# A change to a kernel

A Trainium2 kernel in raw Bass. Each change is traced through the code before it is run; then its result is given, and at the end why.

## The inputs

From the reference program:

~~~python
kernel_name = 'mk_conv_seq_d1_conv_nchw16_r2_d6abf6'
~~~

The reference program's inputs, by name, type and shape:

~~~text
x: float32 [8, 16, 56, 56]
L0_conv_f_ana: float32 [9, 1, 9, 9]
L0_conv_f_syn: float32 [1, 9, 9, 9]
L0_conv_ln1g: float32 [2, 160]
L0_conv_ln1b: float32 [2, 160]
L0_conv_qkvw: float32 [2, 160, 480]
L0_conv_qkvb: float32 [2, 480]
L0_conv_projw: float32 [2, 160, 160]
L0_conv_projb: float32 [2, 160]
L0_conv_rpb: float32 [2, 169, 5]
L0_conv_ln2g: float32 [2, 160]
L0_conv_ln2b: float32 [2, 160]
L0_conv_w1: float32 [2, 160, 640]
L0_conv_b1: float32 [2, 640]
L0_conv_w2: float32 [2, 640, 160]
L0_conv_b2: float32 [2, 160]
L0_conv_linw: float32 [160, 144]
L0_conv_linb: float32 [144]
L0_conv_convw: float32 [16, 160, 1, 1]
L0_conv_convb: float32 [16]
~~~

## The kernel

This version passes the check below. Parts that the changes do not touch are left out, as marked.

~~~python
from contextlib import ExitStack
import concourse.bass as bass
from concourse import mybir
F32 = mybir.dt.float32
F32R = mybir.dt.float32r
ALU = mybir.AluOpType
ACT = mybir.ActivationFunctionType
AX = mybir.AxisListType
B, C, H, W = 8, 16, 56, 56
K, FS, WIN = 9, 9, 7
DIM = K * C + C
HEADS, HD = 5, 32
MLP = 4 * DIM
SHIFT = WIN // 2
EPS = 1e-5
LO, REST = 128, DIM - 128
CR = 3 * REST
CK = CR + 2
TT = 2 * W
NT = H // 2
SR = 2 * WIN
ST = SR // 2
SN = SR * W
SPI = H // SR
NS = B * SPI
HALF = [(0, 4), (4, 3)]
WT = WIN * WIN
WP = 64
QP = WP + WT
GK = 2 * WT
NG = W // (2 * WIN)
VW = HD + 1
SLOT = [0, 1, 3, 4, 2]
SX = HEADS * WT
OC = 256
ZN = 2 * 8 * WP
# ... lines 37 to 42 stand in the diff
ROW0 = (0, 8)
PART = (8 * PR, 7 * PR)
OXN = (K + 1) * WIN
# ... lines 46 to 49 left out
HP = H + SHIFT
YW = W + SHIFT
RB, XW = 4, 32
NB4 = H // RB
XO = W // 2
NP = RB * XO
TB = K * XO
TA = 2 * RB + FS - 2
# ... lines 58 to 62 left out
def view(t, p0, n, off, dims):
    row = t.shape[-1]
    return bass.AP(tensor=t, offset=p0 * row + off, ap=[[row, n]] + [list(d) for d in dims])
def dram(t, off, dims):
    return bass.AP(tensor=t, offset=off, ap=[list(d) for d in dims])
def reach(engine, sem, value):
    if isinstance(value, int) and value <= 0:
        return
    engine.wait_ge(sem, value)
class Ring:
    def __init__(self, uses, banks, readers):
        self.uses, self.banks = uses, banks
        self.at = {u: n for n, u in enumerate(uses)}
        self.weight = [readers.get(u, 1) for u in uses]
    def slot(self, use):
        return self.at[use] % self.banks
    def filled(self, use):
        return self.at[use] // self.banks + 1
    def freed_before(self, use):
        n = self.at[use]
        return sum(self.weight[m] for m in range(n % self.banks, n, self.banks))
    def fills(self, slot):
        return len(range(slot, len(self.uses), self.banks))
    def frees(self, slot):
        return sum(self.weight[slot::self.banks])
# ... lines 88 to 90 left out
        self.of = dict(uses)
# ... lines 92 to 101 left out
def split_passes(nc, out, hi, lo, rest, w_hi, w_lo, w_rest, act_moves):
    pairs = [(hi, w_hi), (lo, w_hi), (hi, w_lo), (rest, w_rest)]
    for n, (a, w) in enumerate(pairs):
        lhs, rhs = (w, a) if act_moves else (a, w)
        last = nc.tensor.matmul(out, lhs, rhs, start=(n == 0), stop=(n == len(pairs) - 1))
    return last
# ... lines 108 to 114 left out
        keep = Persistent(nc, ctx)
# ... lines 116 to 123 left out
        def sb(name, shape, dt=F32):
            return ctx.enter_context(nc.sbuf_tensor(name, shape, dt))
        self.ident = sb("ident", [128, 128])
# ... lines 127 to 134 left out
            self.w["w2", l] = sb(f"w2_{l}", [128, FT * DIM])
# ... lines 136 to 141 left out
class Handed:
# ... lines 143 to 164 left out
    def load_half(self, sp, img, h, t, off, s_y):
        base = img * (H * YW * DIM)
        x0 = h * (W - XW) * DIM
        for r in range(RB):
            b0 = 0 if r == RB - 1 else 1
            row = RB * b0 + r - SHIFT
# ... lines 171 to 176 left out
def phase_a(nc, keep, late, x, f_ana, ln1g, ln1b, qkvw, qkvb, projw, projb, rel, relT, ln2g, ln2b, w1, b1, w2, b2,
            linwT, linb, convwT, convb, wmask, xs0):
    with ExitStack() as ctx:
        def sb(name, shape, dt=F32):
            return ctx.enter_context(nc.sbuf_tensor(name, shape, dt))
# ... lines 182 to 235 left out
        BIAS = [("qkv", 0, 0, 0), ("w1", 0, 1, 0), ("w1", 0, 1, 512), ("qkv", 1, 0, 0), ("w1", 1, 1, 0), ("w1", 1, 1, 512)]
# ... lines 237 to 240 left out
        FOLD = {"fold0": (0, 3), "fold1": (3, 2)}
# ... lines 242 to 251 left out
        def _(sp):
# ... lines 253 to 284 left out
            for t, r0, r1 in ((lwt_a, 0, 128), (lwt_b, 128, K * C)):
                sp.dma_start(t[:, 0:128], linwT[r0:r1, 0:128]).then_inc(s_small, 16)
                full = w2t_a if r0 == 0 else w2t_c
# ... lines 288 to 310 left out
        def _(pool):
            gp = nc.gpsimd
# ... lines 313 to 328 left out
            for r in range(2):
                cols = keep.flip[:, r * W:(r + 1) * W]
# ... lines 331 to 450 left out
        def _(dve):
# ... lines 452 to 469 left out
            def bias_split(m, l):
                rest = keep.w[m, l][2]
                row = raw_c[m, l][CR:CK, :]
# ... lines 473 to 477 left out
            def prep(use):
                dve.wait_ge(s_pfull, USES.index(use) + 1)
                p = prep_bank(use)
                if use[:4] == "bias":
                    m, l, _, c0 = BIAS[int(use[4:])]
                    nn = min(512, raw_c[m, l].shape[1] - c0)
                    row = raw_c[m, l][CR:CK, c0:c0 + nn]
# ... lines 485 to 504 left out
                else:
                    f0, nf = FOLD[use]
                    v.tensor_copy(keep.w["w2", 1][:, f0 * DIM:(f0 + nf) * DIM], p[:, 0:nf * DIM]).then_inc(s_pdve, 1)
# ... lines 508 to 525 left out
        def _(pe):
            def bcast(t, p, col, n):
                return view(t, 0, p, col, [[0, n]])
            def turn(g, q):
                h, bank = q // 2, turn_ps[q % 2]
                reach(pe, s_win, g + 1)
                reach(pe, s_plo, 4 * g + q - 1)
                for w in range(4):
                    off = (4 * (q % 2) + w) * PR * PR + ROW0[h] * PR
                    last = nc.tensor.transpose(bank[0:PART[h], w * 128:(w + 1) * 128], win[:, off:off + PART[h]], keep.ident[:])
                last.then_inc(s_turn, 1)
            def conv(g, c):
                n = g * CG + c
                reach(pe, s_free[n % 4], n // 4)
                cols = slice(c * 128, (c + 1) * 128)
# ... lines 541 to 551 left out
            def prep(use):
# ... lines 553 to 562 left out
                if use[:4] == "bias":
                    m, l, ln, c0 = BIAS[int(use[4:])]
# ... lines 565 to 593 left out
                else:
                    pe.wait_ge(s_pact, len(ON_ACT))
                    f0, nf = FOLD[use]
# ... lines 597 to 611 left out
def phase_b(nc, keep, late, xs0, xs1, ys):
    with ExitStack() as ctx:
        def sb(name, shape, dt=F32):
            return ctx.enter_context(nc.sbuf_tensor(name, shape, dt))
# ... lines 616 to 621 left out
        so = ctx.enter_context(nc.psum_tensor("so", [128, 2 * 512], F32))
# ... lines 623 to 631 left out
        one = sb("one", [TT, 1])
        ln_tmp = [[sb(f"ln_tmp{n}_{k}", [TT, ST]) for k in range(8)] for n in range(2)]
        std = sb("std", [TT, ST])
        z1t = [sb("z1t_hi", [128, ZN], F32R), sb("z1t_lo", [128, ZN], F32R), sb("z1t_rest", [CK, ZN], F32R)]
        z2t = [sb("z2t_hi", [128, SN], F32R), sb("z2t_lo", [128, SN], F32R), sb("z2t_rest", [CK, SN], F32R)]
# ... lines 637 to 643 stand in the diff
        sm = [sb(f"sm{n}", [QP, HEADS * GK]) for n in range(2)]
        pr = [sb(f"pr{n}", [QP, 2 * HEADS * WP]) for n in range(2)]
        pt = sb("pt", [QP, HEADS * GK])
# ... lines 647 to 649 left out
        ht = sb("ht", [128, FT * SN])
# ... lines 651 to 662 left out
        s_hi1, s_hi2, s_oth = sem("z1t_hi_done"), sem("z2t_hi_done"), sem("ot_hi_done")
        s_sfull, s_sadd, s_smax, s_ssub = sem("s_full"), sem("s_add"), sem("s_max"), sem("s_sub")
# ... lines 665 to 674 stand in the diff
        T2_USES = [("T2A0", 0), ("T2C0", 1)]
        G_USES = [(f"G{g}", n) for g, n in enumerate((2, 1, 0, 2, 1, 0, 1, 2, 0, 1))]
# ... lines 677 to 680 left out
        PROJ = [(0, 1), (1, 3), (4, 3)]
        QH = QN // 2
# ... lines 683 to 686 left out
        def bank_a(i, use):
            return ra[ring_a(i).slot(use)]
        def a_full(i, use):
            ring = ring_a(i)
            s = ring.slot(use)
            before = 0 if ring is PRO else PRO.fills(s) + i * RA.fills(s)
            return ra_full[s], before + ring.filled(use)
        def a_room(i, use):
            ring = ring_a(i)
            s = ring.slot(use)
            before = 0 if ring is PRO else PRO.frees(s) + i * RA.frees(s)
            return ra_free[s], before + ring.freed_before(use)
        def a_freed(i, use, readers=None):
            ring = ring_a(i)
            s, n = a_room(i, use)
            return s, n + (ring.weight[ring.at[use]] if readers is None else readers)
        def bank_m(i, lm, use):
            return shared[RM[lm].slot(use)]
# ... lines 705 to 747 left out
        def _(sp):
# ... lines 749 to 769 left out
            def repeat_margins(b):
                img, row = HP * HP * DIM, HP * DIM
                sp.dma_start(dram(xs1, b * img + W * DIM, [[row, H], [1, SHIFT * DIM]]),
                             dram(xs1, b * img, [[row, H], [1, SHIFT * DIM]])).then_inc(s_dup, 16)
                sp.dma_start(dram(xs1, b * img + H * row, [[row, SHIFT], [1, W * DIM]]),
                             dram(xs1, b * img, [[row, SHIFT], [1, W * DIM]])).then_inc(s_dup, 16)
                sp.dma_start(dram(xs1, b * img + H * row + W * DIM, [[row, SHIFT], [1, SHIFT * DIM]]),
                             dram(xs1, b * img, [[row, SHIFT], [1, SHIFT * DIM]])).then_inc(s_dup, 16)
            def body(i, la, lm, ahead=None):
                if ahead is not None:
                    sp.wait_ge(s_norm[0], i + 2)
                    if i == NS - 2:
                        sp.wait_ge(s_dup, 48 * (B - 1))
                    if i == 2 * NS - SPI - 2:
                        sp.wait_ge(s_dup, 48 * B)
                    load(xa, s_xa, i + 2, ahead)
                image, row = divmod(i - 1, SPI)
# ... lines 787 to 795 left out
                if la is not None and i < 2 * NS - 1:
                    sp.wait_ge(*a_freed(i, "P2"))
# ... lines 798 to 821 left out
        def _(pool):
            gp = nc.gpsimd
            def inv_std(i):
                me, se, mo, so = (view(st[0], 0, TT, c, [[6, ST]]) for c in (1, 2, 4, 5))
                total, diff, sq, hdiff, sq1, hsq, sq2, var = ln_tmp[0]
                steps = [[(total[:], me, mo, ALU.add), (diff[:], me, mo, ALU.subtract), (sq[:], se, so, ALU.add)],
                         [(mean[0][:], total[:], half[:], ALU.mult), (hdiff[:], diff[:], half[:], ALU.mult),
                          (sq1[:], sq[:], by_dim[:], ALU.mult)],
                         [(hsq[:], hdiff[:], hdiff[:], ALU.mult), (sq2[:], sq1[:], eps[:], ALU.add)],
                         [(var[:], hsq[:], sq2[:], ALU.add)],
                         [(rs[0][:], var[:], mhalf[:], ALU.pow)]]
                pool.wait_ge(s_st[0], i + 1)
                for k, ops in enumerate(steps):
                    if k:
                        pool.wait_ge(s_rs[0], len(steps) * i + k)
                    for o, x_, y_, op in ops:
                        ins = gp.tensor_tensor(o, x_, y_, op)
                    ins.then_inc(s_rs[0], 1)
                assert len(steps) == RS_STEPS[0]
            def repeat_rest(t, s, t0=0, nt=ST):
                once = view(t, 0, TT, t0 * ZW + 128, [[ZW, nt], [0, 2], [1, REST]])
                gp.tensor_tensor(view(t, 0, TT, t0 * ZW + DIM, [[ZW, nt], [REST, 2], [1, REST]]), once,
                                 view(one, 0, TT, 0, [[0, nt], [0, 2], [0, REST]]), ALU.mult).then_inc(s, 1)
# ... lines 845 to 851 stand in the diff
                    ins = gp.tensor_tensor(x1b[:, t * DIM:(t + 1) * DIM], x1[:, t * DIM:(t + 1) * DIM],
                                           keep.w["b2", 0][:], ALU.add)
                ins.then_inc(s_x1b, 1)
            def base_second(i, hf, t0, nt):
                part = view(x1b, 0, TT, t0 * DIM, [[DIM, nt], [1, DIM]])
                gp.tensor_tensor(part, view(keep.lin_sum, 0, TT, 0, [[0, nt], [1, DIM]]),
                                 view(mean[1], 0, TT, t0, [[1, nt], [0, DIM]]), ALU.mult).then_inc(s_xm, 1)
                pool.wait_ge(s_xm, 2 * (i - NS) + hf + 1)
                ins = gp.tensor_tensor(part, part, view(keep.w["b2", 1], 0, TT, 0, [[0, nt], [1, DIM]]), ALU.add)
                if hf == 1:
                    ins.then_inc(s_x1b, 1)
# ... lines 863 to 872 stand in the diff
                    for t in pr:
                        gp.memset(t[:], 0.0)
# ... lines 875 to 882 stand in the diff
                    gp.tensor_tensor(rs[1][:, t0:t0 + nt], ln_tmp[1][5][:, t0:t0 + nt], mhalf[:, 0:nt], ALU.pow).then_inc(s_pow, 1)
                def turned_rest(hf):
# ... lines 885 to 898 left out
        @block.scalar
        def _(act):
# ... lines 901 to 913 stand in the diff
                    for odd in range(2):
                        last = act_(qm[:, odd * QN + hf * QH:odd * QN + (hf + 1) * QH], bank_a(i, use)[:, 0:QH], ACT.Copy,
                                    scale=keep.qpair[:, odd:odd + 1])
                    last.then_inc(a_freed(i, use)[0], 1)
                def keys(hf):
                    use = f"K{hf}"
                    act.wait_ge(*a_full(i, use))
                    act_(kt[:, hf * QH:(hf + 1) * QH], bank_a(i, use)[:, 0:QH], ACT.Copy).then_inc(a_freed(i, use)[0], 1)
# ... lines 922 to 939 stand in the diff
                         ACT.Exp).then_inc(s_exp, 1)
                def weights_out(j, n):
                    act.wait_ge(s_ptf, n * NG + j + 1)
                    act_(pt[:], pt_ps[0:QP, 0:HEADS * GK], ACT.Copy).then_inc(s_pte, 1)
                def outputs_hi(j):
                    use, n = f"OT{j}", m if j == 0 else i
                    act.wait_ge(*a_full(n, use))
# ... lines 947 to 951 left out
                def t_hi(hf):
                    t0, nt = HALF[hf]
                    for part, dst, rows in (("A", z2t[0], 128), ("C", z2t[2], CR)):
                        use = f"T2{part}{hf}"
                        act.wait_ge(*turned_full(i, lm, use))
                        act_(dst[0:rows, t0 * TT:(t0 + nt) * TT], turned_bank(i, lm, use)[0:rows, 0:nt * TT],
                             ACT.Copy).then_inc(s_hi2, 1)
                def gelu(g):
                    hf, f = divmod(g, FT)
                    t0, nt = HALF[hf]
                    use = f"G{g}"
                    act.wait_ge(*m_full(i, lm, use))
                    act_(ht[:, f * SN + t0 * TT:f * SN + (t0 + nt) * TT], bank_m(i, lm, use)[:, 0:nt * TT],
                         ACT.Gelu_apprx_tanh).then_inc(m_freed(i, lm, use)[0], 1)
                if lm is not None:
# ... lines 967 to 973 stand in the diff
                    gelu(2)
                if lm is not None:
# ... lines 976 to 980 left out
                if lm is not None:
                    gelu(5)
                    gelu(6)
                    gelu(7)
# ... lines 985 to 1009 stand in the diff
                if la is not None:
# ... lines 1011 to 1021 stand in the diff
            v = nc.vector
            def stats(n, x_, i, tiles=range(ST), last=True):
# ... lines 1024 to 1027 left out
            def variance(i, hf):
                t0, nt = HALF[hf]
# ... lines 1030 to 1057 left out
            def body(i, la, lm, ln, more=True):
                m = i - 1
                steady = lm is not None and ln is not None
                def front_lo(hf):
                    t0, nt = HALF[hf]
                    for n, (part, dst, src, p0, rows) in enumerate((("A", z1t[1], z1t[0], 0, 128),
                                                                   ("C", z1t[2], z1t[2], REST, REST))):
                        use = f"T1{part}{hf}"
                        dve.wait_ge(s_hi1, (i + 1) * 4 + 2 * hf + n + 1)
                        dims = [[WIN, nt], [WP, 16], [1, WIN]]
                        v.tensor_tensor(view(dst, p0, rows, t0 * WIN, dims),
                                        view(bank_a(i, use), p0, rows, 0, [[TT, nt], [WIN, 16], [1, WIN]]),
                                        view(src, p0, rows, t0 * WIN, dims).bitcast(F32),
                                        ALU.subtract).then_inc(a_freed(i, use)[0], 1)
# ... lines 1072 to 1084 left out
                def scores_max(j, n_):
                    dve.wait_ge(s_sadd, n_ * NG + j + 1)
                    s3 = sc[:].rearrange("q (g k) -> q g k", k=WT)
                    v.tensor_reduce(mx[:], s3, AX.X, ALU.max).then_inc(s_smax, 1)
                def scores_less_max(j, n_):
# ... lines 1090 to 1094 left out
                    v.tensor_tensor(sm[j % 2][:].rearrange("q (g k) -> q g k", k=WT), s3,
                                    view(mx, 0, QP, 0, [[1, 2 * HEADS], [0, WT]]), ALU.subtract).then_inc(s_ssub, 1)
                def outputs(j):
                    n = i * NG + j + 1
                    if not steady:
                        dve.wait_ge(s_of, n)
                    if j < 2 or ln is not None:
                        dve.wait_ge(s_sfull, n + 2)
                    v.reciprocal(view(rd, 0, QP, 0, [[HEADS, 2], [1, HEADS]]),
                                 view(so, 0, QP, OC + HD, [[512, 2], [VW, HEADS]])).then_inc(s_rec, 1)
                    dve.wait_ge(s_rec, n)
                    v.tensor_tensor(view(os_, 0, QP, 0, [[ZW, 2], [HD, 4], [1, HD]]),
                                    view(so, 0, QP, OC, [[512, 2], [VW, 4], [1, HD]]),
                                    view(rd, 0, QP, 0, [[HEADS, 2], [1, 4], [0, HD]]), ALU.mult)
                    v.tensor_tensor(view(os_, 0, QP, 128, [[ZW, 2], [HD, 3], [1, HD]]),
                                    view(so, 0, QP, OC + 4 * VW, [[512, 2], [0, 3], [1, HD]]),
                                    view(rd, 0, QP, 4, [[HEADS, 2], [0, 3], [0, HD]]), ALU.mult).then_inc(s_od, 1)
                def linear_out(n):
                    use = f"L{n}"
                    t0, nt = LPAIRS[n]
# ... lines 1115 to 1119 left out
                    for t in range(nt):
                        cols = slice((t0 + t) * DIM, (t0 + t + 1) * DIM)
# ... lines 1122 to 1124 left out
                def outputs_lo(j):
                    use, n = f"OT{j}", m if j == 0 else i
                    dve.wait_ge(s_oth, i * NG + j + 1)
                    for dst, src, p0, rows, c0 in ((ot[1], ot[0], 0, 128, 0), (ot[2], ot[2], REST, REST, 2 * QP)):
                        for p in range(2):
                            o = (2 * j + p) * WIN
                            dims = [[W, 2], [TT, WIN], [1, WIN]]
                            ins = v.tensor_tensor(view(dst, p0, rows, o, dims),
                                                  view(bank_a(n, use), p0, rows, c0 + p * QP, [[WP, 2], [WIN, WIN], [1, WIN]]),
                                                  view(src, p0, rows, o, dims).bitcast(F32), ALU.subtract)
                    ins.then_inc(a_freed(n, use)[0], 1)
                def t_lo(hf):
                    t0, nt = HALF[hf]
                    cols = slice(t0 * TT, (t0 + nt) * TT)
# ... lines 1139 to 1144 left out
                def mlp_out(n):
                    use = f"W{n}"
                    t0, nt = PAIRS[n]
                    dve.wait_ge(*m_full(i, lm, use))
                    if n == 0:
                        if lm == 0:
                            dve.wait_ge(s_x1b, m + 1)
                            reach(dve, s_xo, 32 * m)
                        else:
                            for k in range(1, len(LPAIRS)):
                                dve.wait_ge(*m_freed(i, 1, f"L{k}"))
                    cols = slice(t0 * DIM, (t0 + nt) * DIM)
                    v.tensor_tensor((xo if lm == 0 else yz)[:, cols], bank_m(i, lm, use)[0:TT, 0:nt * DIM],
                                    (x1b if lm == 0 else yz)[:, cols], ALU.add).then_inc(m_freed(i, lm, use)[0], 1)
                def residual(n):
                    use = f"P{n}"
                    dve.wait_ge(*a_full(i, use))
                    cols = slice(PROJ[n][0] * DIM, sum(PROJ[n]) * DIM)
                    v.tensor_tensor(x1[:, cols], bank_a(i, use)[0:TT, 0:PROJ[n][1] * DIM], xr[:, cols],
                                    ALU.add).then_inc(a_freed(i, use)[0], 1)
                def x1_stats(n, last):
                    dve.wait_ge(*a_freed(i, f"P{n}"))
                    stats(1, x1, i, range(PROJ[n][0], sum(PROJ[n])), last)
                def xa_stats(n):
                    dve.wait_ge(s_xa, 32 * (n + 1))
                    stats(0, xa, n)
                def xa_normalised(n):
                    dve.wait_ge(s_rs[0], RS_STEPS[0] * (n + 1))
                    normalise(0, z1, xa, 0, ST)
# ... lines 1174 to 1186 left out
                if lm == 1:
                    reach(dve, *linear_freed(i))
                    v.reciprocal(std[:], rs[1][:]).then_inc(s_std, 1)
                if la is not None:
# ... lines 1191 to 1199 stand in the diff
                    outputs(1)
# ... lines 1201 to 1243 stand in the diff
                    residual(0)
                    residual(1)
                    x1_stats(0, False)
# ... lines 1247 to 1252 stand in the diff
                    mlp_out(5)
                if la is not None:
                    x1_stats(2, True)
                    variance(i, 1)
            bodies(body)
# ... lines 1258 to 1266 stand in the diff
                    for t in range(nt):
                        c = (t0 + t) * ZW + f0
                        last = tr(bank_of(use)[0:rows, t * TT:(t + 1) * TT], z[:, c:c + rows], keep.ident[0:TT, 0:TT])
                    last.then_inc(full(use), 1)
            def body(i, la, lm, ln, more=True):
                m = i - 1
                steady = lm is not None and ln is not None
                def room_a(use):
                    reach(pe, *a_room(i, use))
                def filled_a(use, last):
                    last.then_inc(a_full(i, use)[0], 1)
                def room_m(use):
# ... lines 1279 to 1307 stand in the diff
                            pe.wait_ge(*a_freed(n - 1, "B0"))
                            pe.nop(nofuse=True)
                    else:
                        if j == 0:
                            pe.wait_ge(*a_freed(n - 1, "B0"))
                        if j == 2:
                            pe.wait_ge(*a_freed(n - 1, "K1"))
                        reach(pe, s_sadd, n * NG + j)
                        reach(pe, s_od, n * NG + j - 2)
                        pe.nop(nofuse=True)
                    for b in range(HEADS):
# ... lines 1319 to 1329 stand in the diff
                def weights_turned(j, n):
                    pe.wait_ge(s_exp, n * NG + j + 1)
                    if not steady:
                        reach(pe, s_pte, n * NG + j)
                    if lm is not None and j == 2 and not steady:
                        pe.wait_ge(*m_freed(i, lm, "G7" if lm == 0 else "L3"))
                    for h in range(HEADS):
                        last = tr(pt_ps[:, h * GK:h * GK + QP], pr[j % 2][:, SLOT[h] * 2 * WP:(SLOT[h] + 1) * 2 * WP], gather[:])
                    last.then_inc(s_ptf, 1)
                def outputs(j):
                    if steady:
                        if j == 0:
                            pe.wait_ge(*a_freed(m, "K1"))
                        if j >= 2:
                            pe.wait_ge(s_pte, i * NG + j + 1)
                        if j == 3:
                            pe.wait_ge(s_sadd, i * NG + j + 2)
                        if j != 1:
                            pe.nop(nofuse=True)
                    else:
                        pe.wait_ge(s_pte, i * NG + j + 1)
                        pe.wait_ge(*a_freed(m, f"V{j}"))
                        pe.wait_ge(s_sadd, i * NG + (j + 2 if ln is not None else min(j + 2, NG)))
                        reach(pe, s_od, i * NG + j)
                        pe.nop(nofuse=True)
                    for h in range(HEADS):
                        for p in range(2):
                            for w in range(2):
                                last = mm(so[w * WP:w * WP + WT, p * 512 + OC + h * VW:p * 512 + OC + (h + 1) * VW],
                                          pt[p * WP:p * WP + WT, h * GK + w * WT:h * GK + (w + 1) * WT],
                                          vb[p * WP:p * WP + WT, j * VJ + (w * HEADS + h) * VW:j * VJ + (w * HEADS + h + 1) * VW],
                                          start=True, stop=True)
                    last.then_inc(s_of, 1)
# ... lines 1363 to 1369 stand in the diff
                            last = tr(bank_a(n, use)[0:rows, c0 + p * QP:c0 + (p + 1) * QP],
                                      os_[:, p * ZW + f0:p * ZW + f0 + rows], keep.ident[0:QP, 0:QP])
                    last.then_inc(a_full(n, use)[0], 1)
                def mlp_in(gs):
                    for g in gs:
                        use = f"G{g}"
                        hf, f = divmod(g, FT)
                        t0, nt = HALF[hf]
                        if not steady or g not in (0, 1, 2, FT):
                            room_m(use)
                        if g % FT == 0:
                            pe.wait_ge(*turned_freed(i, lm, f"T2C{hf}"))
                        if la is not None and g == 0:
                            pe.wait_ge(s_pte, i * NG + 2)
# ... lines 1384 to 1399 stand in the diff
                    for t in range(PROJ[n][0], sum(PROJ[n])):
                        c = slice(t * TT, (t + 1) * TT)
                        o = (t - PROJ[n][0]) * DIM
                        last = split_passes(nc, bank_a(i, use)[0:TT, o:o + DIM], *[x_[:, c] for x_ in ot],
                                            *[w[:] for w in keep.w["proj", la]], False)
                    filled_a(use, last)
                def linear(ns):
                    for n in ns:
                        use = f"L{n}"
                        t0, nt = LPAIRS[n]
# ... lines 1410 to 1420 left out
                if lm is not None:
                    mlp_turned(0)
                if la is not None:
# ... lines 1424 to 1430 stand in the diff
                    mlp_turned(1)
                    mlp_in(range(3, FT))
                if la is not None:
# ... lines 1434 to 1436 left out
                if lm is not None:
                    mlp_in(range(FT, 2 * FT))
                if lm == 1:
# ... lines 1440 to 1472 stand in the diff
                if ln is not None:
                    scores(1, i + 1)
                if lm is not None:
                    mlp_out(3)
                if la is not None:
# ... lines 1478 to 1485 stand in the diff
                    projection(1)
# ... lines 1487 to 1498 stand in the diff
        def sb(name, shape, dt=F32):
            return ctx.enter_context(nc.sbuf_tensor(name, shape, dt))
        def sem(name):
# ... lines 1502 to 1504 left out
        NC = NB4 * C
# ... lines 1506 to 1519 left out
        one = sb("c_one", [128, 1])
# ... lines 1521 to 1537 left out
        def _(sp):
# ... lines 1539 to 1561 left out
            for u in range(2):
                sp.wait_ge(s_store[u], 16 * (B // 2))
        @block.gpsimd
        def _(pool):
            gp = nc.gpsimd
            gp.memset(one[:], 1.0)
            gp.memset(sel[:], 0.0).then_inc(s_sel, 1)
# ... lines 1569 to 1628 left out
        def _(dve):
# ... lines 1630 to 1633 left out
            def band(n):
                dve.wait_ge(s_bhi, n + 1)
                dims = [[NP, K], [XO, RB], [1, XO]]
# ... lines 1637 to 1665 left out
        def _(pe):
            mm = nc.tensor.matmul
            pe.wait_ge(s_sel, 1 + G)
            def turned(img, u):
# ... lines 1670 to 1672 left out
                for cg in range(2):
                    for h in range(G):
                        cols = slice(h * NC + cg * NP, h * NC + (cg + 1) * NP)
# ... lines 1676 to 1707 left out
def kernel(**inputs):
# ... lines 1709 to 1712 left out
    def padded_pairs(x):
        rows = np.zeros((B // 2, C, 2, PW, PW), x.dtype)
        rows[:, :, :, FS // 2:FS // 2 + H, FS // 2:FS // 2 + W] = x.reshape(B // 2, 2, C, H, W).transpose(0, 2, 1, 3, 4)
        return rows
    def spread_taps(f):
        rows = np.zeros((3 * WIN, PR, K + 1, WIN), f.dtype)
# ... lines 1719 to 1722 left out
    def spread_rows(f):
        rows = np.zeros((2, TA, XW, K, XO), f.dtype)
# ... lines 1725 to 1760 left out
~~~

## The check

Each version is built for the chip and then run in the instruction-level simulator with its race detector on. The run must end, and the outputs must be finite and agree with the reference within bounds. A version can fail by a data race, a semaphore race, a deadlock, NaN or inf, wrong values, a read of memory that it has not written, or a refusal by the build. The simulator fills memory that was never written with NaN and refuses most reads of bytes that still belong to an earlier tile. The race detector takes semaphore waits and drains, with what follows from them, as order. Queue order serves between TensorE's matmuls and transposes, except in the row-tile case below; on another engine it does not order a compute instruction's write after an earlier compute instruction's read, whatever the distance. It also counts as data races, when nothing orders them, two engines on one PSUM bank and 32-partition quadrant, reads included; two matmuls from different row tiles of one tiling mode into one bank and quadrant; and two Pool instructions in which different Q7 cores both read or both write the same 16 partitions, the cores being counted from each operand's start partition. A wait on an engine's compute instruction covers its earlier compute instructions. Most reads of SBUF or PSUM bytes last written under another tensor's name are refused, padding included.

## Change 1, to the kernel above

~~~diff
--- before.py
+++ after.py
@@ -37,6 +37,7 @@
 VJ = 2 * HEADS * VW
 WQ = WT + 1
 QN = 16 * WQ
+VC = 2 * HD + DIM
 FT = MLP // 128
 PR, PW, WPR = WIN + FS - 1, H + FS - 1, W // WIN
 CG = C // 2
@@ -637,7 +638,8 @@
         ot = [sb("ot_hi", [128, SN], F32R), sb("ot_lo", [128, SN], F32R), sb("ot_rest", [CK, SN], F32R)]
         qm = sb("qm", [128, 2 * QN])
         kt = sb("kt", [128, QN])
-        q4, k4 = sb("q4", [128, QN]), sb("k4", [128, QN])
+        qk5 = sb("qk5", [QP, 2 * 128])
+        q4, k4 = sb("q4", [128, NG * QP]), sb("k4", [128, NG * QP])
         vb = sb("vb", [QP, NG * VJ])
         sc = sb("sc", [QP, HEADS * GK])
         mx = sb("mx", [QP, 2 * HEADS])
@@ -665,10 +667,10 @@
         s_exp, s_ptf, s_pte, s_of, s_rec, s_od = (sem("exp_done"), sem("pt_full"), sem("pt_out"), sem("o_full"),
                                                   sem("o_rec"), sem("o_done"))
         s_x1b, s_std, s_xm = sem("x1b_done"), sem("std_done"), sem("x_mean")
-        FRONT = ["T1A0", "T1C0", "T1A1", "T1C1", "Q0", "K0", "B0", "V0", "V1", "Q1", "B1", "K1", "V2", "V3", "OT0"]
+        FRONT = ["T1A0", "T1C0", "T1A1", "T1C1", "V0", "V1", "Q0", "K0", "B0", "V2", "Q1", "V3", "B1", "K1", "OT0"]
         PRO = Ring(FRONT, 3, {})
-        RA = Ring(["T1A0", "T1C0", "OT1", "T1A1", "T1C1", "Q0", "K0", "B0", "V0", "V1", "OT2", "OT3", "P0", "P1", "P2",
-                   "Q1", "B1", "K1", "V2", "V3", "T2A1", "T2C1", "OT0"], 3, {})
+        RA = Ring(["T1A0", "T1C0", "T1A1", "T1C1", "OT1", "V0", "V1", "Q0", "K0", "B0", "OT2", "OT3", "V2", "P0", "P1", "P2",
+                   "Q1", "V3", "B1", "K1", "T2A1", "T2C1", "OT0"], 3, {})
         END = Ring(["OT1", "OT2", "OT3", "P0", "P1", "P2", "T2A1", "T2C1"], 3, {})
         PAIRS = [(0, 2), (2, 1), (3, 1), (4, 1), (5, 1), (6, 1)]
         LPAIRS = [(0, 2), (2, 2), (4, 2), (6, 1)]
@@ -845,7 +847,6 @@
             for t, c in ((half, 0.5), (by_dim, 1.0 / DIM), (eps, EPS), (one, 1.0)):
                 gp.memset(t[:], c)
             gp.memset(mhalf[:], -0.5).then_inc(s_init, 1)
-            gp.memset(q4[:], 0.0)
             pool.wait_ge(s_init, 1)
             def base_first():
                 for t in range(ST):
@@ -863,10 +864,10 @@
             def body(i, la, lm, ln, more=True):
                 m = i - 1
                 def front_rest(n):
-                    inv_std(n)
                     pool.wait_ge(s_norm[0], n + 1)
                     repeat_rest(z1, s_z[0])
                 if lm is None and la is None:
+                    inv_std(0)
                     front_rest(0)
                 if lm is None and la is None:
                     gp.memset(vb[:], 1.0)
@@ -875,8 +876,10 @@
                     gp.tensor_copy(view(gather, 0, QP, 0, [[WT, 2], [1, WT]]),
                                    view(keep.ident, 0, QP, 0, [[WP, 2], [1, WT]]))
                     gp.tensor_copy(gather[:, GK:QP], keep.ident[0:QP, WT:WP]).then_inc(s_clear, 1)
+                if la is not None and ln is not None:
+                    front_rest(i + 1)
                 if more:
-                    front_rest(i + 2)
+                    inv_std(i + 2)
                 def power(hf):
                     t0, nt = HALF[hf]
                     pool.wait_ge(s_rs[1], RS_STEPS[1] * (2 * i + hf + 1))
@@ -901,13 +904,13 @@
             act_ = nc.scalar.activation
             def body(i, la, lm, ln, more=True):
                 m = i - 1
-                def front_hi(hf):
+                def front_hi(part, hf):
                     t0, nt = HALF[hf]
-                    for part, dst, rows in (("A", z1t[0], 128), ("C", z1t[2], CR)):
-                        use = f"T1{part}{hf}"
-                        act.wait_ge(*a_full(i, use))
-                        act_(view(dst, 0, rows, t0 * WIN, [[WIN, nt], [WP, 16], [1, WIN]]),
-                             view(bank_a(i, use), 0, rows, 0, [[TT, nt], [WIN, 16], [1, WIN]]), ACT.Copy).then_inc(s_hi1, 1)
+                    use = f"T1{part}{hf}"
+                    dst, rows = (z1t[0], 128) if part == "A" else (z1t[2], CR)
+                    act.wait_ge(*a_full(i, use))
+                    act_(view(dst, 0, rows, t0 * WIN, [[WIN, nt], [WP, 16], [1, WIN]]),
+                         view(bank_a(i, use), 0, rows, 0, [[TT, nt], [WIN, 16], [1, WIN]]), ACT.Copy).then_inc(s_hi1, 1)
                 def queries(hf):
                     use = f"Q{hf}"
                     act.wait_ge(*a_full(i, use))
@@ -922,18 +925,18 @@
                 def fifth_head(hf):
                     use = f"B{hf}"
                     act.wait_ge(*a_full(i, use))
-                    dims = [[2 * WQ, 4], [1, WT]]
-                    for p in range(2):
-                        act_(view(q4, p * WP, HD, hf * QH + p * WQ, dims), view(bank_a(i, use), 0, HD, p * WQ, dims), ACT.Copy,
-                             scale=float(HD) ** -0.5)
-                        last = act_(view(k4, p * WP, HD, hf * QH + p * WQ, dims), view(bank_a(i, use), HD, HD, p * WQ, dims),
-                                    ACT.Copy)
+                    cols = slice(hf * 2 * QP, (hf + 1) * 2 * QP)
+                    act_(q4[:, cols], bank_a(i, use)[:, 0:2 * QP], ACT.Copy, scale=float(HD) ** -0.5)
+                    for w in range(2):
+                        last = act_(k4[w * WP:w * WP + HD, cols], bank_a(i, use)[w * WP + HD:(w + 1) * WP, 0:2 * QP], ACT.Copy)
                     last.then_inc(a_freed(i, use)[0], 1)
-                def values(j, n):
+                def values(j):
                     use = f"V{j}"
-                    act.wait_ge(*a_full(n, use))
-                    act_(view(vb, 0, QP, j * VJ, [[VW, 2 * HEADS], [1, HD]]),
-                         view(bank_a(n, use), 0, QP, 0, [[HD, 2 * HEADS], [1, HD]]), ACT.Copy).then_inc(a_freed(n, use)[0], 1)
+                    act.wait_ge(*a_full(i, use))
+                    act_(view(vb, 0, QP, j * VJ, [[HEADS * VW, 2], [VW, HEADS], [1, HD]]),
+                         view(bank_a(i, use), 0, QP, 2 * HD, [[VC, 2], [HD, HEADS], [1, HD]]), ACT.Copy)
+                    act_(view(qk5, 0, QP, j % 2 * 128, [[2 * HD, 2], [1, 2 * HD]]),
+                         view(bank_a(i, use), 0, QP, 0, [[VC, 2], [1, 2 * HD]]), ACT.Copy).then_inc(a_freed(i, use)[0], 1)
                 def exps(j, n):
                     act.wait_ge(s_ssub, n * NG + j + 1)
                     act_(view(pr[j % 2], 0, QP, 0, [[WP, 2 * HEADS], [1, WT]]), view(sm[j % 2], 0, QP, 0, [[WT, 2 * HEADS], [1, WT]]),
@@ -967,7 +970,6 @@
                     t_hi(0)
                 if la is not None:
                     weights_out(1, i)
-                    values(3, m)
                 if lm is not None:
                     gelu(0)
                     gelu(1)
@@ -985,25 +987,25 @@
                     gelu(8)
                     gelu(9)
                 if ln is not None:
-                    front_hi(0)
+                    front_hi("A", 0)
+                    front_hi("C", 0)
+                    front_hi("A", 1)
+                if la is not None:
+                    exps(2, i)
+                if ln is not None:
+                    front_hi("C", 1)
                 if la is not None:
                     outputs_hi(1)
-                    exps(2, i)
-                if ln is not None:
-                    front_hi(1)
-                if la is not None:
                     weights_out(2, i)
                     exps(3, i)
                 if ln is not None:
+                    values(0)
+                    values(1)
                     queries(0)
                     keys(0)
                     fifth_head(0)
                 if la is not None:
                     weights_out(3, i)
-                if ln is not None:
-                    values(0, i)
-                    values(1, i)
-                if la is not None:
                     outputs_hi(2)
                 if ln is not None:
                     exps(0, i + 1)
@@ -1011,11 +1013,12 @@
                     outputs_hi(3)
                 if ln is not None:
                     weights_out(0, i + 1)
+                    values(2)
                     exps(1, i + 1)
                     queries(1)
+                    values(3)
                     fifth_head(1)
                     keys(1)
-                    values(2, i)
             bodies(body)
         @block.vector
         def _(dve):
@@ -1191,9 +1194,10 @@
                     outputs(0)
                 if lm is not None:
                     t_lo(1)
+                if la is not None and ln is not None:
+                    xa_normalised(i + 1)
                 if la is not None:
                     outputs_lo(0)
-                if la is not None:
                     scores_biased(3, i, la)
                     scores_max(3, i)
                     scores_less_max(3, i)
@@ -1201,43 +1205,39 @@
                 if lm == 1:
                     for n in range(len(LPAIRS)):
                         linear_out(n)
-                if more and la is not None:
-                    xa_stats(i + 2)
                 if ln is not None:
                     front_lo(0)
+                    front_lo(1)
                 if la is not None:
                     outputs_lo(1)
-                if ln is not None:
-                    front_lo(1)
-                if la is None and lm is None:
-                    xa_stats(1)
                 if lm is not None:
                     mlp_out(0)
                 if more:
-                    xa_normalised(i + 2)
+                    xa_stats(i + 2)
                 if lm is not None:
                     mlp_out(1)
-                    mlp_out(2)
                 if la is not None:
                     outputs(2)
                 if ln is not None:
                     scores_biased(0, i + 1, ln)
                     scores_max(0, i + 1)
+                if lm is not None:
+                    mlp_out(2)
+                if ln is not None:
                     scores_less_max(0, i + 1)
                 if la is not None:
+                    outputs(3)
                     outputs_lo(2)
-                    outputs(3)
                 if ln is not None:
                     scores_biased(1, i + 1, ln)
+                if la is not None:
+                    outputs_lo(3)
+                if ln is not None:
                     scores_max(1, i + 1)
-                if la is not None:
-                    outputs_lo(3)
                 if lm is not None:
                     mlp_out(3)
                 if ln is not None:
                     scores_less_max(1, i + 1)
-                if lm is not None:
-                    mlp_out(4)
                 if la is not None:
                     dve.wait_ge(s_xr, 32 * (i + 1))
                     reach(dve, s_x1b, i)
@@ -1247,6 +1247,9 @@
                     x1_stats(1, True)
                     variance(i, 0)
                     residual(2)
+                if lm is not None:
+                    mlp_out(4)
+                if la is not None:
                     dve.wait_ge(s_pow, 2 * i + 1)
                     normalise(1, z2, x1, *HALF[0])
                 if lm is not None:
@@ -1258,9 +1261,10 @@
         @block.tensor
         def _(pe):
             mm, tr = nc.tensor.matmul, nc.tensor.transpose
-            def turn(z, hf, bank_of, room, full, name, freed_already=()):
+            def turn(z, hf, bank_of, room, full, name, freed_already=(), parts="AC"):
                 t0, nt = HALF[hf]
-                for part, f0, rows in (("A", 0, 128), ("C", 128, CR)):
+                for part in parts:
+                    f0, rows = (0, 128) if part == "A" else (128, CR)
                     use = f"{name}{part}{hf}"
                     if use not in freed_already:
                         reach(pe, *room(use))
@@ -1279,29 +1283,37 @@
                     reach(pe, *m_room(i, lm, use))
                 def filled_m(use, last):
                     last.then_inc(m_full(i, lm, use)[0], 1)
-                def front_turned(hf):
-                    if hf == 0 and not steady:
+                def front_turned(hf, parts="AC"):
+                    if hf == 0:
                         pe.wait_ge(s_z[0], i + 2)
                     turn(z1, hf, lambda u: bank_a(i, u), lambda u: a_room(i, u), lambda u: a_full(i, u)[0], "T1",
-                         ("T1A0",) if steady else ())
+                         ("T1A0",) if steady else (), parts)
                 def front_product(name, hf):
-                    c0, n = {"Q": (0, 128), "K": (128, 128), "B": (256, 2 * HD)}[name]
+                    c0 = {"Q": 0, "K": 128}[name]
                     use = f"{name}{hf}"
-                    if use == "Q0":
+                    room_a(use)
+                    filled_a(use, split_passes(nc, bank_a(i, use)[:, 0:QH], *[view(t, 0, t.shape[0], hf * 4 * WP, [[8 * WP, 2], [WP, 4], [1, WQ]])
+                                                 for t in z1t],
+                                               *[w[:, c0:c0 + 128] for w in keep.w["qkv", ln]], True))
+                def values(j):
+                    use = f"V{j}"
+                    if j == 0:
                         pe.wait_ge(*a_freed(i, "T1C1"))
-                    if use != "Q0" or not steady:
+                    elif j > 1:
                         room_a(use)
-                    filled_a(use, split_passes(nc, bank_a(i, use)[0:n, 0:QH], *[view(t, 0, t.shape[0], hf * 4 * WP, [[8 * WP, 2], [WP, 4], [1, WQ]])
-                                                 for t in z1t],
-                                               *[w[:, c0:c0 + n] for w in keep.w["qkv", ln]], True))
-                def values(j, n, l):
-                    use = f"V{j}"
-                    reach(pe, *a_room(n, use))
-                    wv = [w[:, 2 * DIM:3 * DIM] for w in keep.w["qkv", l]]
+                    wv = [w[:, 2 * 128:3 * DIM] for w in keep.w["qkv", ln]]
                     for w in range(2):
                         c = slice((8 * w + 2 * j) * WP, (8 * w + 2 * j) * WP + QP + 1)
-                        last = split_passes(nc, bank_a(n, use)[0:QP + 1, w * DIM:(w + 1) * DIM], *[t[:, c] for t in z1t], *wv, False)
-                    last.then_inc(a_full(n, use)[0], 1)
+                        last = split_passes(nc, bank_a(i, use)[0:QP + 1, w * VC:(w + 1) * VC], *[t[:, c] for t in z1t], *wv, False)
+                    filled_a(use, last)
+                def fifth_head(hf):
+                    use = f"B{hf}"
+                    pe.wait_ge(*a_freed(i, f"V{2 * hf + 1}"))
+                    if hf == 1:
+                        room_a(use)
+                    for k in range(2):
+                        last = tr(bank_a(i, use)[:, k * QP:(k + 1) * QP], qk5[:, k * 128:(k + 1) * 128], keep.ident[0:QP, 0:QP])
+                    filled_a(use, last)
                 def scores(j, n):
                     if steady:
                         if j == 0:
@@ -1319,11 +1331,15 @@
                         for row in range(2):
                             c0 = row * SX + b * WT
                             h, p = SLOT.index(c0 // GK), c0 // WT % 2
-                            rows = slice(row * WP, (row + 1) * WP)
                             for w in range(2):
-                                c = j // 2 * QH + w * (4 * WQ) + (2 * (j % 2) + p) * WQ
-                                q = qm[rows, h % 2 * QN + c:h % 2 * QN + c + WT] if h < 4 else q4[rows, c:c + WT]
-                                k = (kt if h < 4 else k4)[rows, c:c + WT]
+                                if h < 4:
+                                    rows = slice(row * WP, (row + 1) * WP)
+                                    c = j // 2 * QH + w * (4 * WQ) + (2 * (j % 2) + p) * WQ
+                                    q, k = qm[rows, h % 2 * QN + c:h % 2 * QN + c + WT], kt[rows, c:c + WT]
+                                else:
+                                    rows = slice(w * WP, (w + 1) * WP)
+                                    c = j * QP + p * WP
+                                    q, k = q4[rows, c:c + WT], k4[rows, c:c + WT]
                                 last = mm(so[w * WP:w * WP + WT, row * 512 + b * WT:row * 512 + (b + 1) * WT], q, k,
                                           start=True, stop=True)
                     last.then_inc(s_sfull, 1)
@@ -1363,7 +1379,7 @@
                 def outputs_turned(j):
                     use, n = f"OT{j}", m if j == 0 else i
                     pe.wait_ge(s_od, i * NG + j + 1)
-                    if not steady:
+                    if not steady or j == 1:
                         reach(pe, *a_room(n, use))
                     for f0, rows, c0 in ((0, 128, 0), (128, CR, 2 * QP)):
                         for p in range(2):
@@ -1384,16 +1400,19 @@
                         last = split_passes(nc, bank_m(i, lm, use)[:, 0:nt * TT], *[t[:, t0 * TT:(t0 + nt) * TT] for t in z2t],
                                             *[w[:, f * 128:(f + 1) * 128] for w in keep.w["w1", lm]], True)
                         filled_m(use, last)
-                def mlp_out(n):
+                def mlp_out(n, u0=0, u1=None):
                     use = f"W{n}"
                     t0, nt = PAIRS[n]
-                    room_m(use)
-                    for t in range(nt):
-                        for f in range(FT):
-                            c = f * SN + (t0 + t) * TT
-                            last = mm(bank_m(i, lm, use)[0:TT, t * DIM:(t + 1) * DIM], ht[:, c:c + TT],
-                                      keep.w["w2", lm][:, f * DIM:(f + 1) * DIM], start=(f == 0), stop=(f == FT - 1))
-                    filled_m(use, last)
+                    if u0 == 0:
+                        room_m(use)
+                    u1 = nt * FT if u1 is None else u1
+                    for u in range(u0, u1):
+                        t, f = divmod(u, FT)
+                        c = f * SN + (t0 + t) * TT
+                        last = mm(bank_m(i, lm, use)[0:TT, t * DIM:(t + 1) * DIM], ht[:, c:c + TT],
+                                  keep.w["w2", lm][:, f * DIM:(f + 1) * DIM], start=(f == 0), stop=(f == FT - 1))
+                    if u1 == nt * FT:
+                        filled_m(use, last)
                 def projection(n):
                     use = f"P{n}"
                     room_a(use)
@@ -1424,7 +1443,6 @@
                     outputs(0)
                     scores(2, i)
                     weights_turned(1, i)
-                    values(3, m, la)
                 if lm is not None:
                     mlp_in(range(3))
                 if lm is not None:
@@ -1440,33 +1458,35 @@
                     linear(range(len(LPAIRS)))
                 if ln is not None:
                     front_turned(0)
+                    front_turned(1, "A")
+                if lm is not None:
+                    mlp_out(0, 0, FT)
+                if ln is not None:
+                    front_turned(1, "C")
                 if la is not None:
                     outputs_turned(1)
                 if lm is not None:
-                    mlp_out(0)
-                if ln is not None:
-                    front_turned(1)
+                    mlp_out(0, FT)
                 if la is not None:
                     weights_turned(2, i)
                 if lm is None and la is None:
                     pe.wait_ge(s_clear, 2)
-                if lm is not None:
-                    mlp_out(1)
-                if ln is not None:
+                if ln is not None:
+                    values(0)
+                    values(1)
                     front_product("Q", 0)
                     front_product("K", 0)
-                    front_product("B", 0)
+                    fifth_head(0)
+                if lm is not None:
+                    mlp_out(1)
+                if la is not None:
+                    outputs(2)
+                if ln is not None:
+                    scores(0, i + 1)
+                if la is not None:
+                    weights_turned(3, i)
                 if lm is not None:
                     mlp_out(2)
-                if la is not None:
-                    outputs(2)
-                if ln is not None:
-                    scores(0, i + 1)
-                if la is not None:
-                    weights_turned(3, i)
-                if ln is not None:
-                    values(0, i, ln)
-                    values(1, i, ln)
                 if la is not None:
                     outputs_turned(2)
                     outputs(3)
@@ -1478,8 +1498,9 @@
                     outputs_turned(3)
                 if ln is not None:
                     weights_turned(0, i + 1)
-                if lm is not None:
-                    mlp_out(4)
+                    values(2)
+                if lm is not None:
+                    mlp_out(4, 0, 2)
                 if la is not None:
                     pe.wait_ge(*a_freed(i, "OT3"))
                     projection(0)
@@ -1487,12 +1508,16 @@
                     projection(2)
                 if ln is not None:
                     front_product("Q", 1)
-                    front_product("B", 1)
-                if lm is not None:
-                    mlp_out(5)
+                    values(3)
+                if lm is not None:
+                    mlp_out(4, 2)
+                    mlp_out(5, 0, 2)
+                if ln is not None:
+                    fifth_head(1)
+                if lm is not None:
+                    mlp_out(5, 2)
                 if ln is not None:
                     front_product("K", 1)
-                    values(2, i, ln)
             bodies(body)
 def phase_c(nc, keep, late, out):
     with ExitStack() as ctx:
~~~

### Trace

1. Hunks in order.
 - Constants: VC is added.
 - Buffers: qk5 [QP, 256] is added, and q4 and k4 become [128, NG*QP].
 - Rings: FRONT and RA are reordered, with V0 and V1 before Q0, K0 and B0.
 - Pool: the q4 memset goes; front_rest loses inv_std and moves to i+1.
 - ACT: front_hi is split by part; fifth_head and values are rewritten around qk5; the call order changes.
 - DVE: the xa_normalised call stands earlier in the body and takes i+1 instead of i+2, xa_stats stands later, and the outputs and mlp_out calls are permuted.
 - PE: turn takes parts, values widens to VC columns, fifth_head becomes two transposes, scores takes a new row choice for h == 4, OT1 gets a room wait, mlp_out is split, and the order changes.

2. Shapes.
 - DIM = 9*16+16 = 160, REST = 32, CR = 96, CK = 98, WT = 49, WP = 64, QP = 113, VC = 64+160 = 224.
 - `wv = [w[:, 2 * 128:3 * DIM] ...]` is columns 256 to 479, which is 224 wide and equals VC.
 - Two rows take 448 of 512 fp32 columns, so one bank holds them.
 - The old products had B at 256 (64 wide) and V at 320, so the new slice is B followed by V. Shapes agree.

3. Does the qk5 data reach the right place?
 - ACT `values(j)` copies bank columns w*224..w*224+63 to qk5 columns (j%2)*128 + w*64.
 - Transposing `qk5[:, k*128:(k+1)*128]` gives partition w*64+c, where c 0..31 is q and 32..63 is k. The column is k*113 + p*64 + position.
 - q4 takes `cols` from hf*226, so j = 2hf+k sits at j*113. Scores reads `c = j * QP + p * WP`, and the last column is 3*113+64+49 = 452 = NG*QP. The indices agree.

4. Is q4 or k4 read unwritten, with the memset gone?
 - q4 is written on all 128 partitions and all 226 columns per half, so its removed memset is not needed.
 - ACT's copies write k4 only on rows 0..31 and 64..95, and scores reads 64 rows of it.
 - The old scores also read 64 rows of k4 while only 32 per half were copied in. The printed Pool and ACT lines hold no clear of k4, so any clear lies in left-out lines such as 1030 to 1057; that cannot be judged here. If those rows are zero, q4's k values in rows 32..63 cancel.

5. Is qk5 overwritten under the transposes?
 - V2's copy waits for a_full V2. PE issues V2 after the B0 transposes, and a wait on an engine's compute instruction covers its earlier compute instructions.
 - V0 of the next trip likewise follows the B1 transposes.
 - In the other direction, PE has `pe.wait_ge(*a_freed(i, f"V{2 * hf + 1}"))`, whose increment follows the qk5 copy of the odd j. This pair is ordered.

6. Ring order against PE order in a steady trip.
 - RA has 23 uses over 3 slots. PE issues T1A0, T1C0, T1A1, T1C1, OT1, V0, V1, Q0, K0, B0, OT2, OT3, V2, P0 to P2, Q1, V3, B1, K1, the list's order.
 - V0 is index 5, slot 2, predecessor T1A1. V1 is index 6, slot 0, predecessor T1C1. Both are covered by the T1C1 wait, since DVE frees A before C.
 - B0 is index 9, slot 0, predecessor V1, which is waited on. V2 is index 12, predecessor B0, with room_a. B1 is index 18, predecessor P2, with room_a.
 - In PRO, V0 is index 4 (after T1C0), V1 is 5 (after T1A1) and B0 is 8 (after V1). No slot is taken early.

7. Is there a cycle?
 - ACT before values(0) needs OT1, weights_turned(2) and exps(3)'s input. PE issues OT1 and weights_turned(2) before V0, and DVE's scores_less_max(3) is earlier.
 - ACT's weights_out(3) needs PE past B0, and B0 needs only ACT's values(1), which is earlier.
 - ACT's values(2) needs V2, which PE issues after weights_turned(0), which needs exps(0), which is earlier in ACT. No cycle shows in the printed lines.

8. Norm pipeline.
 - Pool's front_rest(i+1) waits for s_norm i+2, raised by DVE's xa_normalised(i+1) in the same body. inv_std(i+2) follows it, so rs[0] is rewritten only after that normalise.
 - At i = -1, inv_std(0), front_rest(0), then inv_std(1) stay in step. `pe.wait_ge(s_z[0], i + 2)` is now taken on every trip. The counts hold.

9. Row tiles in scores.
 - For h < 4 the operands are partitions row*64..row*64+63, and the output goes to bank `row` (`row * 512`) at partitions w*64. So bank 0 is fed by row tile 0 and bank 1 by row tile 64.
 - The old h == 4 used the same rows. `outputs` also keeps `pt[p * WP:...]` with bank p.
 - The new branch has `rows = slice(w * WP, (w + 1) * WP)` while the output stays at `row * 512`. Does this put two row tiles into one bank and quadrant?

10. By hand, with SX = 245 and slot = (row*5+b)//2.
 - h = 4 is slot 2, so (b=0,row=1) and (b=4,row=0).
 - b=0,row=1,w=0: row tile 0 writes so[0:49] of bank 1.
 - b=0,row=1,w=1: row tile 64 writes so[64:113] of bank 1.
 - b=1,row=1 has index 6, slot 3, h=2. Its w=0 uses rows 64..127 and writes so[0:49] of bank 1.
 - So row tiles 0 and 64 both write bank 1, quadrants 0 and 1, with three matmuls issued between them and no wait in the loop.
 - Both have K = 64 and M = 49, so it is the same 64 by 64 tiling mode.
 - b=4,row=0,w=1 repeats it: row tile 64 writes bank 0, partitions 64..112, where b=3 used row tile 0.

11. Does queue order close this? The check states that it does not serve across row tiles. The Trainium skill's PSUM page says that different row tiles cannot access one bank at the same time, that software must synchronise them, and that two such writes into one bank and quadrant raise the collision. The columns are disjoint, but the hazard goes by bank and quadrant. Only `last.then_inc(s_sfull, 1)` follows the loop, and nothing inside it orders the pair.

12. Weighing. The row-tile conflict stands in the first scores(0, 0) and in every later one, on every schedule. The k4 rows rest on unseen lines, and the other traced orders hold. The forecast is a data race reported between two TensorE writes into `so`.

Verdict before the run: it fails with a data race (chance of passing: 8 in 100).

### Result

The version failed with a data race.

~~~text
PsumBankConflict: PSUM bank conflict (core 0): PE WRITE(so) and the earlier PE WRITE(so) both use PSUM bank 6, partitions 0-31, and nothing orders them: the earlier instruction is PE instruction #597 and engine PE is only synchronized with PE instructions through #594. PSUM collision: two Tensor Engine matmuls from different row tiles (stationary operands at SBUF partitions 0 and 64, tiling mode 64x64) write the same PSUM bank quadrant (partitions 0-48 and 0-48) without ordering. The PE array runs different row tiles of one tiling mode concurrently; on trn2 this is NRT error 1004 (PSUM_COLLISION) at 4 or more fp32 columns per matmul and silently wrong sums at 1-2 columns.
Prior Instruction I-21501 :  PE Matmult out=[dt.float32@so_set+512:[[1024, 49], [1, 49]]] in=[dt.float32@k4_set+64:[[452, 64], [1, 49]], dt.float32@q4_set+64:[[452, 64], [1, 49]]] start_tensor_calc=True stop_tensor_calc=True tile_size=(64, 64) tile_position=(0, 0) 
Current Instruction I-21505 :  PE Matmult out=[dt.float32@so_set+561:[[1024, 49], [1, 49]]] in=[dt.float32@kt_set+51200:[[800, 64], [1, 49]], dt.float32@qm_set+102400:[[1600, 64], [1, 49]]] start_tensor_calc=True stop_tensor_calc=True tile_size=(64, 64) tile_position=(64, 0) 
~~~

## Trying a fix

Steps 9 to 11 found this fault. I-21501, `k4` and `q4` at tile (0, 0), and I-21505, `kt` and `qm` at tile (64, 0), both write bank 6, partitions 0-48, at offsets 512 and 561. Fifth-head products with `w != row` need a wait after the rest.

~~~diff
--- before.py
+++ after.py
@@ -668,4 +668,5 @@
                                                   sem("o_rec"), sem("o_done"))
         s_x1b, s_std, s_xm = sem("x1b_done"), sem("std_done"), sem("x_mean")
+        s_tile = sem("tile_order")
         FRONT = ["T1A0", "T1C0", "T1A1", "T1C1", "V0", "V1", "Q0", "K0", "B0", "V2", "Q1", "V3", "B1", "K1", "OT0"]
         PRO = Ring(FRONT, 3, {})
@@ -1328,9 +1329,15 @@
                         reach(pe, s_od, n * NG + j - 2)
                         pe.nop(nofuse=True)
-                    for b in range(HEADS):
+                    for cross, b in [(c_, b_) for c_ in range(2) for b_ in range(HEADS)]:
+                        if cross == 1 and b == 0:
+                            last.then_inc(s_tile, 1)
+                            pe.wait_ge(s_tile, n * NG + j + 1)
+                            pe.nop(nofuse=True)
                         for row in range(2):
                             c0 = row * SX + b * WT
                             h, p = SLOT.index(c0 // GK), c0 // WT % 2
                             for w in range(2):
+                                if (h == 4 and w != row) != (cross == 1):
+                                    continue
                                 if h < 4:
                                     rows = slice(row * WP, (row + 1) * WP)
~~~

The first 18 matmuls use the row tile of their own bank, as `outputs` does. The wait covers them, and the last two write different banks; `s_sfull` still follows all 20. Later writes to `so` come after DVE's read of these scores, likely in steady trips too. `s_tile` rises once per `scores` call, in the order `s_sfull` uses. The risks are one more semaphore, the clear of `k4` in unseen lines, and another fault hidden so far. Chance of passing: 72 in 100.

The patched version passed the check.

The run confirms that the wait on `s_tile` ends the reported conflict and that nothing else fails in the simulator; the patched version was not run on a chip. It cures the fault. It gives up the overlap of the last two products with the 18 before them. That later writes to `so` follow DVE's read in steady trips, and that `k4` is cleared, were guesses at left-out lines. The other place for a cure is ACT's `fifth_head`: for h == 4 the value of `p` equals `row`, so `q4` and `k4` laid out with `p` on the partitions, as before the change, would keep one row tile per bank.

## Why change 1 failed

The deciding rule comes from the message, the check and the skill's PSUM page: different row tiles of one tiling mode need ordering in one bank and quadrant. Before the change `rows` followed `row` for every head, so each half of `so` had one row tile and needed no wait. A chip would be harmed: the message and the PSUM page name error 1004 at 4 or more columns, and these matmuls have 49 (not run).

The trace in hindsight. The forecast was right. Steps 9 and 10 decided it.

One slip, in step 3: "the last column is 3*113+64+49 = 452". That is the exclusive end; the last column is 451, and the bounds still hold.

Step 4 left k4's rows 32 to 63 and 96 to 127 to unseen lines. The patched version's copies still skip them and its matmuls still read them, so its pass makes a clear in left-out lines likely. Step 8's "At i = -1" rests on left-out `bodies`. Steps 5 to 7 concern synchronisation that the patch leaves as it was; its pass supports them in the simulator. No second fault showed.

To carry over. When a change alters which partitions a matmul's operands start at, or where its output goes, list row tile against output bank and quadrant for all matmuls that write there, in this loop and next to it: two from different row tiles of one tiling mode in one bank quadrant need an order that rests on a semaphore wait or a drain, directly or through another engine, since queue order does not serve there.
